# A change to a kernel

A Trainium2 kernel in raw Bass. Each change is traced through the code before it is run; then its result is given, and at the end why.

## The inputs

The reference program's inputs, by name, type and shape:

~~~text
dense_ctx: float32 [2048, 16]
ids: int32 [2048, 24]
tbl_0: float32 [125000, 16]
tbl_1: float32 [125000, 16]
tbl_2: float32 [125000, 16]
tbl_3: float32 [1250, 16]
tbl_4: float32 [12500, 16]
tbl_5: float32 [1250, 16]
tbl_6: float32 [12500, 16]
tbl_7: float32 [125000, 16]
tbl_8: float32 [125000, 16]
tbl_9: float32 [1000, 16]
tbl_10: float32 [125000, 16]
tbl_11: float32 [1250, 16]
tbl_12: float32 [12500, 16]
tbl_13: float32 [125000, 16]
tbl_14: float32 [125000, 16]
tbl_15: float32 [125000, 16]
tbl_16: float32 [125000, 16]
tbl_17: float32 [12500, 16]
tbl_18: float32 [12500, 16]
tbl_19: float32 [1000, 16]
tbl_20: float32 [125000, 16]
tbl_21: float32 [12500, 16]
tbl_22: float32 [125000, 16]
tbl_23: float32 [1000, 16]
W_top1: float32 [208, 512]
b_top1: float32 [512]
W_top2: float32 [512, 256]
b_top2: float32 [256]
W_top3: float32 [256, 1]
L0_rec_W0: float32 [576, 64]
L0_rec_W1: float32 [1536, 64]
L0_rec_W2: float32 [1536, 64]
~~~

## The kernel

This version passes the check below.

~~~python
from contextlib import ExitStack
import concourse.bass as bass
from concourse import mybir
F32 = mybir.dt.float32
BF16 = mybir.dt.bfloat16
I32 = mybir.dt.int32
U32 = mybir.dt.uint32
ALU = mybir.AluOpType
ACT = mybir.ActivationFunctionType
AX = mybir.AxisListType
B, F, D, H, DENSE = 2048, 24, 16, 64, 16
T1, T2 = 512, 256
TB = 128
TILES = B // TB
PAIRS = 2 * TILES
PB = TB // 2
COLS = PB * D
BLK = COLS // 2
BB = BLK // D
CH = COLS // 128
CB = 128 // D
PARTS = 3
KX = PARTS * F
SH = F // 2 + 1
SHC = 5
L0_ROWS = [SHC * F, SHC * F, 2 * F + F // 2]
FC = F // 2
GF = FC + 1
FC_STEPS = FC // 2
WIDE = [(1, 3, 5), (0, 1, 3, 5)]
WIDE_AT = sorted({*WIDE[0], *WIDE[1]})
GP = 4
def spread_schedule():
    a = [("two", 0, i) for i in range(FC_STEPS)]
    b = [("two", 1, i) for i in range(FC_STEPS)]
    s = [("one", i) for i in range(3)]
    full = [a[0], a[1], s[0], a[2], a[3], s[1], a[4], a[5], s[2]] + b
    return full, s, a + b
FULL, FIRST, LAST = spread_schedule()
PER_SLOT = len(FULL)
SPREADS = PER_SLOT - len(WIDE[0] + WIDE[1])
NZ = 5
PICKS = [FC * 128, 3 * SHC * F, F, 128]
class Slot:
    def __init__(self, q, r, number=None):
        self.q, self.r = q, r
        n = number
        self.one = n is None or n < PAIRS
        self.two = n is None or 1 <= n <= PAIRS
        self.gram = n is None or 2 <= n
        self.steps = FULL if self.one and self.two else FIRST if self.one else LAST if self.two else []
        self.split = n != 0 and (r % 2 == 0 or n == 1) and (n is None or n <= PAIRS - 4)
        self.turn = r % 2 == 1 and (n is None or n <= PAIRS - 3)
        self.group_ends = self.gram and (r - 2) % GP == GP - 1
        self.number = n
        self.done = 0 if n == 0 else q * PER_SLOT - (PER_SLOT - 3)
        self.spreads_done = 0 if n == 0 else q * SPREADS - (SPREADS - 3)
        self.spread_at = [p for p, step in enumerate(self.steps) if step[0] == "one" or step[2] not in WIDE[step[1]]]
    def nth(self, pos):
        return self.done + (pos + 1)
    def nth_of(self, *step):
        return self.nth(self.steps.index(step))
    def nth_spread(self, pos):
        return self.spreads_done + (self.spread_at.index(pos) + 1)
    def place(self, pos):
        return (self.spread_at.index(pos) + (self.number != 0)) % 2
    def buffer(self, pos):
        return (pos + (3 if self.number != 0 else 0)) % NZ
assert PER_SLOT % NZ == 0 and SPREADS % 2 == 0
def tower(nc, x):
    with ExitStack() as ctx:
        def sb(name, shape, dt=F32):
            return ctx.enter_context(nc.sbuf_tensor(name, shape, dt))
        def sem(name):
            return ctx.enter_context(nc.semaphore(name))
        w0a = sb("w0a", [SHC * F, 3, H])
        w0b = sb("w0b", [SHC * F, 3, H])
        w1 = sb("w1", [128, FC, H])
        w2 = sb("w2", [128, FC, H])
        wt1a = sb("wt1a", [2 * H, T1])
        wt1b = sb("wt1b", [H + DENSE, T1])
        wt2 = sb("wt2", [128, T1 // 128, T2])
        wt3 = sb("wt3", [128, T2 // 128])
        bt1 = sb("bt1", [128, T1 // 128])
        bt2 = sb("bt2", [128, T2 // 128])
        picks = sb("picks", [128, sum(PICKS)], BF16)
        at = [sum(PICKS[:n]) for n in range(len(PICKS) + 1)]
        spread_two = picks[0:KX, at[0]:at[1]].rearrange("k (c m) -> k c m", c=FC)
        spread_one = picks[0:KX, at[1]:at[2]].rearrange("k (c m) -> k c m", c=3)
        collect = picks[0:KX, at[2]:at[3]]
        ident = picks[:, at[3]:at[4]]
        fold = sb("fold", [128, H])
        own_row = sb("own_row", [128, CB])
        idx = sb("idx", [128, 2, F], I32)
        emb = sb("emb", [TB, 2, F, D])
        rest = sb("rest", [TB, F, D])
        parts = sb("parts", [TB, D, PARTS, F], BF16)
        x0s = sb("x0s", [KX, 2, TB * D], BF16)
        rep = sb("rep", [SHC * F, 2, COLS])
        prod = sb("prod", [128, NZ, 2, BLK])
        x1 = sb("x1", [128, 2, COLS])
        x2 = sb("x2", [128, COLS])
        x2t = sb("x2t", [128, CH, H])
        x0t = sb("x0t", [128, 2, CH, F])
        diag = sb("diag", [128, 2, CH, CB, 1 + F])
        sum1 = sb("sum1", [128, PAIRS * BB])
        gram = sb("gram", [128, GF, GP * PB])
        wide = sb("wide", [128, 2, len(WIDE_AT), 2, COLS])
        z12 = sb("z12", [2 * H, B])
        z0d = sb("z0d", [H + DENSE, B])
        h1 = [x1[:].rearrange("p a c -> p (a c)"),
              diag[:].rearrange("p a c b f -> p (a c b f)")[:, 0:4 * 512]]
        h2 = [x2[:, :], sb("h2b", [128, 1024])[:, :]] + [prod[:, n].rearrange("p b c -> p (b c)") for n in range(2)]
        y = sb("y", [128, 512])
        ps = [ctx.enter_context(nc.psum_tensor(f"spread{i}", [128, 2, BLK], F32)) for i in range(2)]
        acc1 = ctx.enter_context(nc.psum_tensor("acc1", [128, BLK], F32))
        acc2 = ctx.enter_context(nc.psum_tensor("acc2", [128, BLK], F32))
        misc = [ctx.enter_context(nc.psum_tensor(f"misc{i}", [128, BLK], F32)) for i in range(2)]
        weights_in = sem("weights_in")
        ids_in = [sem(f"ids_in{i}") for i in range(2)]
        gathered = [sem(f"gathered{i}") for i in range(2)]
        stored = sem("stored")
        w0_zeroed, w0_summed = sem("w0_zeroed"), sem("w0_summed")
        diag_ones, picks_done = sem("diag_ones"), sem("picks_done")
        hi_done, rest_done, mid_done, lo_done = sem("hi_done"), sem("rest_done"), sem("mid_done"), sem("lo_done")
        turned, turn_copied = sem("turned"), sem("turn_copied")
        rep_in = [sem(f"rep_in{i}") for i in range(2)]
        spread = sem("spread")
        multiplied = sem("multiplied")
        contracted = sem("contracted")
        acc1_summed, x1_copied, x2_copied = sem("acc1_summed"), sem("x1_copied"), sem("x2_copied")
        x0t_ready, x0t_copied = sem("x0t_ready"), sem("x0t_copied")
        diag_done = sem("diag_done")
        x2t_ready, x2t_copied = sem("x2t_ready"), sem("x2t_copied")
        gram_ready, gram_copied = sem("gram_ready"), sem("gram_copied")
        out2_ready, z12_copied, z0_copied = sem("out2_ready"), sem("z12_copied"), sem("z0_copied")
        x0_stored = sem("x0_stored")
        wide_in = [sem(f"wide_in{i}") for i in range(2)]
        mm1_ready, h1_done = sem("mm1_ready"), sem("h1_done")
        mm2_ready, h2_done = sem("mm2_ready"), sem("h2_done")
        mm3_ready, y_done = sem("mm3_ready"), sem("y_done")
        picks_f32 = prod[:].rearrange("p a b c -> p (a b c)")[:, 0:sum(PICKS)]
        loads = [
            (picks_f32, x["picks"]), (fold[:, :], x["fold"]), (own_row[:, :], x["own_row"]),
        ]
        w0s = x["w0_lower"].shape[0]
        loads += [(w0a[0:SHC * F, c, :], x["w0_upper"][c * SHC * F:(c + 1) * SHC * F, :]) for c in range(2)]
        loads += [(w0a[0:L0_ROWS[2], 2, :], x["w0_upper"][2 * SHC * F:w0s + F, :])]
        loads += [(w0b[F:SHC * F, 0, :], x["w0_lower"][0:(SHC - 1) * F, :]),
                  (w0b[0:SHC * F, 1, :], x["w0_lower"][(SHC - 1) * F:(2 * SHC - 1) * F, :]),
                  (w0b[0:L0_ROWS[2], 2, :], x["w0_lower"][(2 * SHC - 1) * F:w0s, :])]
        loads += [(w1[:, :, :], x["w1"].rearrange("(c p) o -> p c o", p=128))]
        loads += [(w2[:, :, :], x["w2"].rearrange("(c p) o -> p c o", p=128))]
        loads += [(wt1a[:, :], x["wt1"][H:3 * H, :]), (wt1b[0:H, :], x["wt1"][0:H, :]),
                  (wt1b[H:H + DENSE, :], x["wt1"][3 * H:3 * H + DENSE, :]),
                  (z0d[H:H + DENSE, :], x["dense_t"]), (wt2[:, :, :], x["wt2"].rearrange("(c p) n -> p c n", p=128)),
                  (wt3[:, :], x["wt3"]), (bt1[:, :], x["bt1"]), (bt2[:, :], x["bt2"])]
        ALL_LOADED = 16 * len(loads)
        def gathers_of(tile):
            return 16 * F * (tile // 2 + 1)
        def wide_loads(p):
            return 16 * 2 * len(WIDE_AT) * (p // 2 + 1)
        def rep_loads(p):
            return 16 * SHC * (p // 2 + 1)
        block = ctx.enter_context(nc.Block())
        @block.sync
        def _(sp):
            def fetch_ids(s, tile, before):
                sp.wait_ge(gathered[s], before)
                sp.dma_start(idx[:, s, :], x["ids"][bass.ds(tile * TB, TB), :]).then_inc(ids_in[s], 16)
            def store_x0(s, tile, gathered_value):
                sp.wait_ge(gathered[s], gathered_value)
                sp.dma_start(x["x0_rows"].rearrange("f (b d) -> b f d", d=D)[bass.ds(tile * TB, TB)], emb[:, s])\
                  .then_inc(x0_stored, 16)
                sp.wait_ge(x0_stored, tile * 16 + 16)
            def load_rep(p, parity):
                for k in range(SHC):
                    sp.dma_start(rep[k * F:(k + 1) * F, parity, :], x["x0_rows"][:, bass.ds(p * COLS, COLS)])\
                      .then_inc(rep_in[parity], 16)
            def load_wide(p, parity):
                rows = x["x0_rows"].rearrange("(i k h) n -> h i k n", k=2, h=2)
                for n, i in enumerate(WIDE_AT):
                    blocks = [blk for blk in range(2) if i in WIDE[blk]]
                    first, cols = blocks[0] * BLK, len(blocks) * BLK
                    for half in range(2):
                        src = rows[half, i:i + 1, :, bass.ds(p * COLS + first, cols)].broadcast_to([H, 2, cols])
                        sp.dma_start(wide[H * half:H * half + H, parity, n, :, first:first + cols], src)\
                          .then_inc(wide_in[parity], 16)
            for t in range(2):
                sp.dma_start(idx[:, t, :], x["ids"][t * TB:(t + 1) * TB, :]).then_inc(ids_in[t], 16)
            for dst, src in loads:
                sp.dma_start(dst, src).then_inc(weights_in, 16)
            store_x0(0, 0, gathers_of(0))
            load_rep(0, 0)
            fetch_ids(0, 2, gathers_of(0))
            load_rep(1, 1)
            load_wide(0, 0)
            load_wide(1, 1)
            store_x0(1, 1, gathers_of(1))
            sp.wait_ge(multiplied, 3)
            load_rep(2, 0)
            fetch_ids(1, 3, gathers_of(1))
            def slot_loads(p, r, tile, gathered_value, ids, last):
                sp.wait_ge(multiplied, p * PER_SLOT - (PER_SLOT - 3))
                load_wide(p, r % 2)
                if tile is not None:
                    s = (r // 2 + 1) % 2
                    store_x0(s, tile, gathered_value)
                if not last:
                    load_rep(p + 1, (r + 1) % 2)
                if ids:
                    fetch_ids(s, tile + 2, gathered_value)
            with sp.Fori(0, (PAIRS - 8) // 4) as i:
                for j in range(4):
                    odd = j % 2 == 1
                    slot_loads(i * 4 + (2 + j), (2 + j) % 4, i * 2 + (3 + j) // 2 if odd else None,
                               i * (16 * F) + 16 * F * ((3 + j) // 4 + 1), odd, False)
            for p in range(PAIRS - 6, PAIRS):
                tile = (p + 1) // 2 if p % 2 and p < PAIRS - 1 else None
                slot_loads(p, p % 4, tile, gathers_of(tile) if tile else None, False, p == PAIRS - 1)
            sp.wait_ge(y_done, 1)
            sp.dma_start(x["out"].rearrange("(n b) a -> n (b a)", n=4), y[0:128:32, :]).then_inc(stored, 16)
            sp.wait_ge(stored, 16)
        @block.gpsimd
        def _(pool):
            def gather(s, first, last):
                for f in range(first, last):
                    nc.gpsimd.indirect_dma_start(
                        out=emb[:, s, f, :], out_offset=None, in_=x["tables"][f],
                        in_offset=bass.IndirectOffsetOnAxis(ap=idx[:, s, f:f + 1].bitcast(U32), axis=0),
                    ).then_inc(gathered[s], 16)
            def diagonals(slot):
                q, s = slot.q, (slot.r - 1) % 2
                pool.wait_ge(x0t_copied, q)
                if slot.gram:
                    pool.wait_ge(gram_ready, q * 2 - 3)
                nc.gpsimd.tensor_tensor(
                    diag[:, s, :, :, 1:1 + F], x0t[:, s, :, :].unsqueeze(2).broadcast_to([128, CH, CB, F]),
                    own_row[:, :].unsqueeze(1).unsqueeze(3).broadcast_to([128, CH, CB, F]), ALU.mult,
                ).then_inc(diag_done, 1)
            for s in range(2):
                pool.wait_ge(ids_in[s], 16)
                gather(s, 0, F)
            pool.wait_ge(weights_in, ALL_LOADED)
            for s in range(2):
                nc.gpsimd.tensor_copy(diag[:, s, :, :, 0],
                                      own_row[:, :].unsqueeze(1).broadcast_to([128, CH, CB])).then_inc(diag_ones, 1)
            def slot_work(slot, fetch):
                s, half = slot.r // 2, slot.r % 2
                if fetch and half == 0:
                    if slot.number is None:
                        ids_value, rest_value = fetch
                    else:
                        t = slot.q // 2
                        ids_value, rest_value = 16 * ((t + 2) // 2 + 1), t + 1
                    pool.wait_ge(ids_in[s], ids_value)
                    pool.wait_ge(rest_done, rest_value)
                    pool.wait_ge(x0_stored, rest_value * 16)
                if slot.two:
                    diagonals(slot)
                if fetch:
                    gather(s, half * F // 2, (half + 1) * F // 2)
            slot_work(Slot(0, 0, 0), True)
            slot_work(Slot(1, 1, 1), True)
            with pool.Fori(0, (PAIRS - 8) // 4) as i:
                for j in range(4):
                    t0 = 1 + j // 2
                    slot_work(Slot(i * 4 + (2 + j), (2 + j) % 4),
                              (i * 16 + 16 * ((t0 + 2) // 2 + 1), i * 2 + (t0 + 1)))
            for n in range(PAIRS - 6, PAIRS + 1):
                slot_work(Slot(n, n % 4, n), n < PAIRS - 4)
        @block.scalar
        def _(act):
            copy = ACT.Copy
            def split_hi(s, gathered_value, turned_value):
                act.wait_ge(gathered[s], gathered_value)
                if turned_value is not None:
                    act.wait_ge(turned, turned_value)
                nc.scalar.activation(parts[:, :, 0, :].rearrange("p d f -> p f d"), emb[:, s, :, :], copy)\
                    .then_inc(hi_done, 1)
            def split_mid(rest_value):
                act.wait_ge(rest_done, rest_value)
                nc.scalar.activation(parts[:, :, 1, :].rearrange("p d f -> p f d"), rest[:, :, :], copy)\
                    .then_inc(mid_done, 1)
            def copy_turned(s, g, value):
                act.wait_ge(turned, value)
                nc.scalar.activation(
                    x0s[:, s, :].rearrange("k (b d) -> k d b", d=D)[:, g * 8:g * 8 + 8, :],
                    misc[g][0:KX, :].bitcast(BF16).rearrange("k (d b) -> k d b", b=TB), copy,
                ).then_inc(turn_copied, 1)
            def copy_x1(slot):
                act.wait_ge(acc1_summed, slot.q + 1)
                for blk in range(2):
                    for half in range(2):
                        c = nc.scalar.activation(x1[H * half:H * half + H, slot.r % 2, blk * BLK:(blk + 1) * BLK],
                                                 acc1[H * blk:H * blk + H, :], copy)
                c.then_inc(x1_copied, 1)
            def copy_x2(slot, blk):
                act.wait_ge(contracted, slot.nth_of("two", blk, FC_STEPS - 1))
                nc.scalar.activation(x2[:, blk * BLK:(blk + 1) * BLK], acc2[:, :], copy).then_inc(x2_copied, 1)
            def copy_gram(slot, part):
                q = slot.q
                act.wait_ge(gram_ready, q * 2 + (part - 3))
                cols = CH // 2 * CB
                first = (slot.r - 2) % GP * PB + part * cols
                nc.scalar.activation(
                    gram[:, :, first:first + cols].rearrange("p f (c b) -> p c b f", b=CB),
                    misc[part][:, 0:cols * GF].rearrange("p (c b f) -> p c b f", b=CB, f=GF), copy,
                ).then_inc(gram_copied, 1)
            def copy_sum1():
                z0 = z0d[0:H, :].rearrange("p (q k b) -> p k q b", k=2, b=BB)
                for k in range(2):
                    last = nc.scalar.activation(z0[:, k], sum1[H * k:H * k + H, :].rearrange("p (q b) -> p q b", b=BB), copy)
                last.then_inc(z0_copied, 1)
            def hidden1(nb):
                for m in range(T1 // 128):
                    n = nb * (T1 // 128) + m
                    act.wait_ge(mm1_ready, n + 1)
                    if m == 0 and nb >= 2:
                        act.wait_ge(mm2_ready, 2 * (nb - 1))
                    nc.scalar.activation(h1[nb % 2][:, m * 512:(m + 1) * 512], ps[n % 2][:, 0, :], ACT.Relu,
                                         bias=bt1[:, m:m + 1]).then_inc(h1_done, 1)
            def copy_out2(g):
                act.wait_ge(out2_ready, g + 1)
                for k in range(2):
                    half = GP * PB // 2
                    nc.scalar.activation(z12[H:2 * H, bass.ds(g * (GP * PB) + k * half, half)],
                                         misc[0][H * k:H * k + H, 0:half], copy)
                nc.scalar.activation(z12[0:H, bass.ds(g * (GP * PB), GP * PB)], gram[0:H, 0, :], copy)\
                    .then_inc(z12_copied, 1)
            def slot_work(slot, gathered_value, group):
                q, r = slot.q, slot.r
                tile_s = (1 if slot.number == 1 else r // 2 + 1) % 2
                if slot.split:
                    T = 1 if slot.number == 1 else None
                    split_hi(tile_s, gathered_value, 2 if T else q + 2)
                if slot.two:
                    act.wait_ge(x0t_ready, q)
                    if slot.number != 1:
                        act.wait_ge(diag_done, q - 1)
                    nc.scalar.activation(x0t[:, (r - 1) % 2, :, :], misc[0][:, 0:CH * F].rearrange("p (c f) -> p c f", f=F),
                                         copy).then_inc(x0t_copied, 1)
                if slot.gram:
                    act.wait_ge(x2t_ready, q - 1)
                    nc.scalar.activation(x2t[:, :, :], misc[1][:, :].rearrange("p (c o) -> p c o", o=H), copy)\
                        .then_inc(x2t_copied, 1)
                    if not slot.two:
                        hidden1(0)
                    copy_gram(slot, 0)
                if slot.split:
                    split_mid(2 if slot.number == 1 else T_of(slot))
                if slot.gram:
                    copy_gram(slot, 1)
                if slot.turn:
                    copy_turned(((r + 1) // 2) % 2, 0, q + 2)
                    copy_turned(((r + 1) // 2) % 2, 1, q + 3)
                if slot.two:
                    copy_x2(slot, 0)
                if slot.one:
                    copy_x1(slot)
                if slot.gram and not slot.two:
                    hidden1(1)
                if slot.group_ends:
                    copy_out2(group)
                if slot.two:
                    copy_x2(slot, 1)
            def T_of(slot):
                return slot.half + 2 if slot.half is not None else slot.q // 2 + 2
            act.wait_ge(weights_in, ALL_LOADED)
            nc.scalar.activation(picks[:, :], picks_f32, copy).then_inc(picks_done, 1)
            split_hi(0, gathers_of(0), None)
            split_mid(1)
            copy_turned(0, 0, 1)
            copy_turned(0, 1, 2)
            for n in (0, 1):
                slot = Slot(n, n, n)
                slot.half = None
                slot_work(slot, gathers_of(1), None)
            with act.Fori(0, (PAIRS - 4) // 4) as i:
                for j in range(4):
                    slot = Slot(i * 4 + (2 + j), (2 + j) % 4)
                    slot.half = i * 2 + (1 + j // 2)
                    slot_work(slot, i * (16 * F) + 16 * F * ((2 + j // 2) // 2 + 1), i)
            for n in range(PAIRS - 2, PAIRS + 2):
                slot = Slot(n, n % 4, n)
                slot.half = None
                slot_work(slot, None, PAIRS // GP - 1)
                if n == PAIRS:
                    copy_sum1()
            hidden1(2)
            hidden1(3)
        @block.vector
        def _(dve):
            def split_rest(s, hi_value):
                dve.wait_ge(hi_done, hi_value)
                nc.vector.tensor_tensor(rest[:, :, :], emb[:, s, :, :], parts[:, :, 0, :].rearrange("p d f -> p f d"),
                                        ALU.subtract).then_inc(rest_done, 1)
            def split_lo(mid_value):
                dve.wait_ge(mid_done, mid_value)
                nc.vector.tensor_tensor(parts[:, :, 2, :].rearrange("p d f -> p f d"), rest[:, :, :],
                                        parts[:, :, 1, :].rearrange("p d f -> p f d"), ALU.subtract)\
                    .then_inc(lo_done, 1)
            def product(slot, pos, step):
                nth = slot.nth(pos)
                if slot.number is None or nth - NZ > 0:
                    dve.wait_ge(contracted, nth - NZ)
                through_psum = pos in slot.spread_at
                if through_psum:
                    dve.wait_ge(spread, slot.nth_spread(pos))
                    src = ps[slot.place(pos)]
                dst = prod[:, slot.buffer(pos)]
                if step[0] == "one":
                    if step[1] == 0:
                        dve.wait_ge(rep_in[slot.r % 2], slot.rep_value)
                    rows = L0_ROWS[step[1]]
                    nc.vector.tensor_tensor(dst[0:rows].rearrange("p a c -> p (a c)"), src[0:rows].rearrange("p a c -> p (a c)"),
                                            rep[0:rows, slot.r % 2, :], ALU.mult).then_inc(multiplied, 1)
                else:
                    _, blk, i = step
                    if i == 0 and blk == 0:
                        dve.wait_ge(x1_copied, slot.q)
                    if not through_psum:
                        if i == WIDE[0][0] and blk == 0:
                            dve.wait_ge(wide_in[(slot.r - 1) % 2], slot.wide_value)
                        src = wide[:, (slot.r - 1) % 2, WIDE_AT.index(i), :, blk * BLK:(blk + 1) * BLK]
                    xx = x1[:, (slot.r - 1) % 2, blk * BLK:(blk + 1) * BLK].unsqueeze(1).broadcast_to([128, 2, BLK])
                    nc.vector.tensor_tensor(dst, src[:, :, :], xx, ALU.mult).then_inc(multiplied, 1)
            def sum_x1(slot):
                dve.wait_ge(contracted, slot.nth_of("one", 2))
                nc.vector.tensor_reduce(sum1[:, bass.ds(slot.q * BB, BB)], acc1[:, :].rearrange("p (b d) -> p b d", d=D),
                                        AX.X, ALU.add).then_inc(acc1_summed, 1)
            def slot_work(slot):
                T = None
                for pos, step in enumerate(slot.steps):
                    product(slot, pos, step)
                    if slot.split and pos == 2:
                        split_rest(slot.split_s, slot.split_value)
                    if slot.split and pos == 6:
                        split_lo(slot.split_value)
                    if slot.one and pos == (10 if slot.steps is FULL else 2):
                        sum_x1(slot)
            nc.vector.memset(w0b[0:F, 0, :], 0.0).then_inc(w0_zeroed, 1)
            dve.wait_ge(weights_in, ALL_LOADED)
            dve.wait_ge(w0_zeroed, 1)
            nc.vector.tensor_tensor(w0a[:, 0:2, :], w0a[:, 0:2, :], w0b[:, 0:2, :], ALU.add).then_inc(w0_summed, 1)
            nc.vector.tensor_tensor(w0a[0:L0_ROWS[2], 2, :], w0a[0:L0_ROWS[2], 2, :], w0b[0:L0_ROWS[2], 2, :], ALU.add)\
                .then_inc(w0_summed, 1)
            split_rest(0, 1)
            split_lo(1)
            for n in (0, 1):
                slot = Slot(n, n, n)
                slot.split_s, slot.split_value, slot.wide_value = 1, 2, wide_loads(0)
                slot.rep_value = rep_loads(n)
                slot_work(slot)
            with dve.Fori(0, (PAIRS - 4) // 4) as i:
                for j in range(4):
                    slot = Slot(i * 4 + (2 + j), (2 + j) % 4)
                    slot.split_s = (j // 2) % 2
                    slot.split_value = i * 2 + (3 + j // 2)
                    slot.wide_value = i * (2 * wide_loads(0)) + wide_loads(1 + j)
                    slot.rep_value = i * (2 * rep_loads(0)) + rep_loads(2 + j)
                    slot_work(slot)
            for n in range(PAIRS - 2, PAIRS + 2):
                slot = Slot(n, n % 4, n)
                slot.wide_value, slot.rep_value = wide_loads(n - 1), rep_loads(n)
                slot_work(slot)
            for nb in range(4):
                for m in range(2):
                    dve.wait_ge(mm2_ready, 2 * nb + m + 1)
                    nc.vector.tensor_scalar(h2[nb][:, m * 512:(m + 1) * 512], ps[m][:, 1, :], bt2[:, m:m + 1], 0.0,
                                            ALU.add, ALU.max).then_inc(h2_done, 1)
            dve.wait_ge(mm3_ready, 1)
            nc.vector.tensor_copy(y[:, :], acc1[:, :]).then_inc(y_done, 1)
        @block.tensor
        def _(pe):
            def turn(s_group, value):
                g = s_group
                if g == 0:
                    pe.wait_ge(lo_done, value)
                dst = misc[g][0:KX, :].bitcast(BF16)
                for k in range(8):
                    m = nc.tensor.transpose(dst[:, k * TB:(k + 1) * TB],
                                            parts[:, g * 8 + k, :, :].rearrange("b p f -> b (p f)"), ident[:, :])
                m.then_inc(turned, 1)
            def spread_into(slot, pos):
                step = slot.steps[pos]
                dst = ps[slot.place(pos)]
                if step[0] == "two":
                    _, blk, i = step
                    r = (slot.r - 1) % 4
                    base = (r % 2) * COLS + blk * BLK
                    for k in range(2):
                        m = nc.tensor.matmul(dst[:, k, :], spread_two[:, 2 * i + k, :],
                                             x0s[:, r // 2, base:base + BLK], start=True, stop=True)
                    m.then_inc(spread, 1)
                    return
                c, rows = step[1], L0_ROWS[step[1]]
                if c == 0 and slot.r % 2 == 0:
                    pe.wait_ge(turn_copied, slot.q + 2)
                base = (slot.r % 2) * COLS
                for blk in range(2):
                    m = nc.tensor.matmul(dst[0:rows, blk, :], spread_one[:, c, 0:rows],
                                         x0s[:, slot.r // 2, base + blk * BLK:base + (blk + 1) * BLK], start=True, stop=True)
                m.then_inc(spread, 1)
            def contract(slot, pos):
                step, z = slot.steps[pos], prod[:, slot.buffer(pos)]
                if step[0] == "one":
                    c, rows = step[1], L0_ROWS[step[1]]
                    if c == 0 and (slot.number is None or slot.number > 0):
                        pe.wait_ge(x1_copied, slot.q)
                    for blk in range(2):
                        m = nc.tensor.matmul(acc1[H * blk:H * blk + H, :], w0a[0:rows, c, :], z[0:rows, blk, :],
                                             start=c == 0, stop=c == 2)
                    m.then_inc(contracted, 1)
                    return
                _, blk, i = step
                if i == 0 and (blk == 1 or slot.number != 1):
                    pe.wait_ge(x2_copied, slot.q * 2 + (blk - 2))
                for k in range(2):
                    m = nc.tensor.matmul(acc2[H * k:H * k + H, :], w1[:, 2 * i + k, :], z[:, k, :],
                                         start=i == 0, stop=i == FC_STEPS - 1)
                m.then_inc(contracted, 1)
            def gram_before(slot):
                return slot.number >= PAIRS if slot.number is not None and slot.r % 2 == 0 else slot.r % 2 == 1 and slot.number != 1
            def collect_x0t(slot):
                r = (slot.r - 1) % 4
                if gram_before(slot):
                    pe.wait_ge(gram_copied, slot.q * 2 - 5)
                for c in range(CH):
                    base = (r % 2) * COLS + c * 128
                    m = nc.tensor.matmul(misc[0][:, c * F:(c + 1) * F], x0s[:, r // 2, base:base + 128], collect[:, :],
                                         start=True, stop=True)
                m.then_inc(x0t_ready, 1)
            def turn_x2(slot, blk):
                q = slot.q
                pe.wait_ge(x2_copied, q * 2 + (blk - 3))
                if blk == 0 and gram_before(slot):
                    pe.wait_ge(gram_copied, q * 2 - 4)
                half = CH // 2
                for c in range(blk * half, (blk + 1) * half):
                    m = nc.tensor.matmul(misc[1][:, c * H:(c + 1) * H], x2[:, c * 128:(c + 1) * 128], fold[:, :],
                                         start=True, stop=True)
                if blk == 1:
                    m.then_inc(x2t_ready, 1)
            def gram_of(slot, part):
                q, s = slot.q, slot.r % 2
                if part == 0:
                    pe.wait_ge(x2t_copied, q - 1)
                    pe.wait_ge(diag_done, q - 1)
                    if slot.two:
                        pe.wait_ge(x0t_copied, q)
                    else:
                        pe.wait_ge(gram_copied, q * 2 - 5)
                width = CB * GF
                for c in range(CH // 2):
                    for odd in range(2):
                        ch = part * (CH // 2) + c
                        m = nc.tensor.matmul(misc[part][H * odd:H * odd + H, c * width:(c + 1) * width], x2t[:, ch, :],
                                             diag[:, s, ch, :, FC * odd:FC * odd + GF], start=True, stop=True)
                m.then_inc(gram_ready, 1)
            def sum_group(slot):
                pe.wait_ge(gram_copied, slot.q * 2 - 2)
                if slot.turn:
                    pe.wait_ge(turn_copied, slot.q + 2)
                half = GP * PB // 2
                for c in range(FC):
                    for k in range(2):
                        m = nc.tensor.matmul(misc[0][H * k:H * k + H, 0:half], w2[:, c, :],
                                             gram[:, 1 + c, k * half:(k + 1) * half], start=c == 0, stop=c == FC - 1)
                m.then_inc(out2_ready, 1)
            def layer1(nb):
                if nb == 0:
                    pe.wait_ge(z0_copied, 1)
                if nb == 3:
                    pe.wait_ge(z12_copied, PAIRS // GP)
                cols = slice(nb * 512, (nb + 1) * 512)
                for m_ in range(4):
                    n = nb * 4 + m_
                    if n >= 2:
                        pe.wait_ge(h1_done, n - 1)
                    nc.tensor.matmul(ps[n % 2][:, 0, :], wt1a[:, m_ * 128:(m_ + 1) * 128], z12[:, cols], start=True, stop=False)
                    nc.tensor.matmul(ps[n % 2][:, 0, :], wt1b[:, m_ * 128:(m_ + 1) * 128], z0d[:, cols], start=False, stop=True)\
                        .then_inc(mm1_ready, 1)
            def slot_work(slot, after, lo_value, group=None):
                q = slot.q
                count = len(slot.steps)
                for pos in range(max(count, 1)):
                    if slot.steps:
                        pe.wait_ge(multiplied, slot.nth(pos))
                        if pos in slot.spread_at:
                            ahead = slot.spread_at.index(pos) + 2
                            if ahead < len(slot.spread_at):
                                spread_into(slot, slot.spread_at[ahead])
                            elif after.steps:
                                spread_into(after, after.spread_at[ahead - len(slot.spread_at)])
                        contract(slot, pos)
                    if pos == 0 and slot.two:
                        collect_x0t(slot)
                    if pos == 0 and slot.gram:
                        turn_x2(slot, 0)
                    if slot.gram and pos == (1 if count else 0):
                        turn_x2(slot, 1)
                        if not count:
                            layer1(0)
                    if slot.gram and pos == (3 if count else 0):
                        gram_of(slot, 0)
                    if slot.gram and pos == (4 if count else 0):
                        gram_of(slot, 1)
                        if not count:
                            layer1(1)
                    if slot.turn and pos == (7 if slot.number == 1 else 6):
                        if slot.gram:
                            pe.wait_ge(gram_copied, q * 2 - 3)
                        else:
                            pe.wait_ge(x0t_copied, q)
                        turn(0, lo_value)
                    if slot.turn and pos == (8 if slot.number == 1 else 7):
                        if slot.gram:
                            pe.wait_ge(gram_copied, q * 2 - 2)
                        turn(1, None)
                    if slot.group_ends and pos == (11 if count else 0):
                        sum_group(slot)
                    if slot.group_ends and count and pos == count - 1:
                        pe.wait_ge(z12_copied, group + 1)
            pe.wait_ge(weights_in, ALL_LOADED)
            pe.wait_ge(picks_done, 1)
            turn(0, 1)
            turn(1, None)
            pe.wait_ge(turn_copied, 2)
            first, second = Slot(0, 0, 0), Slot(1, 1, 1)
            spread_into(first, 0)
            spread_into(first, 1)
            pe.wait_ge(w0_summed, 2)
            slot_work(first, second, None)
            slot_work(second, Slot(2, 2, 2), 2)
            with pe.Fori(0, (PAIRS - 4) // 4) as i:
                for j in range(4):
                    slot_work(Slot(i * 4 + (2 + j), (2 + j) % 4), Slot(i * 4 + (3 + j), (3 + j) % 4),
                              i * 2 + ((3 + j) // 2 + 1), i)
            for n in range(PAIRS - 2, PAIRS + 2):
                slot_work(Slot(n, n % 4, n), Slot(n + 1, (n + 1) % 4, n + 1), None, PAIRS // GP - 1)
            def layer2(nb):
                pe.wait_ge(h1_done, 4 * nb + 4)
                if nb > 0:
                    pe.wait_ge(h2_done, 2 * nb)
                for m_ in range(2):
                    for k in range(4):
                        m = nc.tensor.matmul(ps[m_][:, 1, :], wt2[:, k, m_ * 128:(m_ + 1) * 128],
                                             h1[nb % 2][:, k * 512:(k + 1) * 512], start=k == 0, stop=k == 3)
                    m.then_inc(mm2_ready, 1)
            for nb in range(4):
                layer2(nb)
                if nb + 2 < 4:
                    layer1(nb + 2)
            pe.wait_ge(h2_done, 8)
            for k in range(2):
                for nb in range(4):
                    m = nc.tensor.matmul(acc1[32 * nb:32 * nb + 32, :], wt3[:, k:k + 1].broadcast_to([128, 32]),
                                         h2[nb][:, k * 512:(k + 1) * 512], start=k == 0, stop=k == 1)
            m.then_inc(mm3_ready, 1)
def selections(np):
    row_f = np.arange(KX) % F
    two = row_f[:, None, None] == (2 * np.arange(FC)[:, None] + np.arange(128)[None, :] // H)[None]
    m = np.arange(SHC * F)
    fields = [(m % F + SHC * c + m // F) % F for c in range(3)]
    one = np.stack([row_f[:, None] == f[None, :] for f in fields], axis=1)
    order = list(range(0, F, 2)) + list(range(1, F, 2))
    picks = np.zeros((128, sum(PICKS)), np.float32)
    picks[0:KX, 0:-128] = np.concatenate(
        [two.reshape(KX, -1), one.reshape(KX, -1), row_f[:, None] == np.array(order)[None, :]], axis=1)
    picks[:, -128:] = np.eye(128)
    own_row = np.zeros((128, CB), np.float32)
    own_row[:] = np.arange(128)[:, None] // D == np.arange(CB)[None, :]
    return {"picks": picks, "fold": np.concatenate([np.eye(H, dtype=np.float32)] * (128 // H)), "own_row": own_row}
def unordered_pairs():
    upper, lower = [], []
    for k in range(SH):
        for f in range(F if k < SH - 1 else F // 2):
            g = (f + k) % F
            upper.append(f * F + g)
            if k:
                lower.append(g * F + f)
    return upper, lower
def kernel(**inputs):
    import numpy as np
    import concourse.bacc as bacc
    from concourse.bass_utils import run_bass_kernel_spmd
    upper, lower = unordered_pairs()
    w0 = np.asarray(inputs["L0_rec_W0"])
    arrays = {
        "dense_t": np.ascontiguousarray(np.asarray(inputs["dense_ctx"]).T), "ids": inputs["ids"],
        "w0_upper": np.ascontiguousarray(w0[upper]), "w0_lower": np.ascontiguousarray(w0[lower]),
        "w1": inputs["L0_rec_W1"], "w2": inputs["L0_rec_W2"], "wt1": inputs["W_top1"], "wt2": inputs["W_top2"],
        "wt3": inputs["W_top3"].reshape(-1, 128).T, "bt1": inputs["b_top1"].reshape(-1, 128).T,
        "bt2": inputs["b_top2"].reshape(-1, 128).T,
    } | {f"table{f}": inputs[f"tbl_{f}"] for f in range(F)}
    arrays = {n: np.ascontiguousarray(a) for n, a in arrays.items()} | selections(np)
    nc = bacc.Bacc("TRN2", target_bir_lowering=False, num_devices=1)
    aps = {n: nc.dram_tensor(f"in_{n}", a.shape, mybir.dt.from_np(a.dtype), kind="ExternalInput").ap()
           for n, a in arrays.items()}
    aps["tables"] = [aps.pop(f"table{f}") for f in range(F)]
    aps["x0_rows"] = nc.dram_tensor("x0_rows", (F, B * D), F32, kind="Internal").ap()
    aps["out"] = nc.dram_tensor("out", (B, 1), F32, kind="ExternalOutput").ap()
    tower(nc, aps)
    r = run_bass_kernel_spmd(nc, [{f"in_{n}": a for n, a in arrays.items()}], core_ids=[0])
    return r.results[0]["out"]
~~~

## The check

Each version is built for the chip and then run in the instruction-level simulator with its race detector on. The run must end, and the outputs must be finite and agree with the reference within bounds. A version can fail by a data race, a semaphore race, a deadlock, NaN or inf, wrong values, a read of memory that it has not written, or a refusal by the build. The simulator fills memory that was never written with NaN and refuses most reads of bytes that still belong to an earlier tile. The race detector takes semaphore waits and drains, with what follows from them, as order. Queue order serves between TensorE's matmuls and transposes, except in the row-tile case below; on another engine it does not order a compute instruction's write after an earlier compute instruction's read, whatever the distance. It also counts as data races, when nothing orders them, two engines on one PSUM bank and 32-partition quadrant, reads included; two matmuls from different row tiles of one tiling mode into one bank and quadrant; and two Pool instructions in which different Q7 cores both read or both write the same 16 partitions, the cores being counted from each operand's start partition. A wait on an engine's compute instruction covers its earlier compute instructions. Most reads of SBUF or PSUM bytes last written under another tensor's name are refused, padding included.

## Change 1, to the kernel above

~~~diff
--- before.py
+++ after.py
@@ -27,18 +27,19 @@
 FC = F // 2
 GF = FC + 1
 FC_STEPS = FC // 2
-WIDE = [(1, 3, 5), (0, 1, 3, 5)]
+WIDE = [(1, 3, 4, 5), (1, 3, 5)]
 WIDE_AT = sorted({*WIDE[0], *WIDE[1]})
 GP = 4
 def spread_schedule():
-    a = [("two", 0, i) for i in range(FC_STEPS)]
-    b = [("two", 1, i) for i in range(FC_STEPS)]
+    a, b = [[("two", blk, i) for i in (0, 1, 2, 3, 4, 5)] for blk in range(2)]
     s = [("one", i) for i in range(3)]
-    full = [a[0], a[1], s[0], a[2], a[3], s[1], a[4], a[5], s[2]] + b
-    return full, s, a + b
+    full = [a[0], a[1], s[0], a[3], a[2], a[4], s[1], a[5], s[2], b[1], b[0], b[3], b[2], b[5], b[4]]
+    return full, s, [step for step in full if step[0] == "two"]
 FULL, FIRST, LAST = spread_schedule()
 PER_SLOT = len(FULL)
 SPREADS = PER_SLOT - len(WIDE[0] + WIDE[1])
+SUM_AT = 11
+LAG = 1
 NZ = 5
 PICKS = [FC * 128, 3 * SHC * F, F, 128]
 class Slot:
@@ -58,8 +59,8 @@
         self.spread_at = [p for p, step in enumerate(self.steps) if step[0] == "one" or step[2] not in WIDE[step[1]]]
     def nth(self, pos):
         return self.done + (pos + 1)
-    def nth_of(self, *step):
-        return self.nth(self.steps.index(step))
+    def of(self, *kind):
+        return [p for p, step in enumerate(self.steps) if step[:len(kind)] == kind]
     def nth_spread(self, pos):
         return self.spreads_done + (self.spread_at.index(pos) + 1)
     def place(self, pos):
@@ -296,7 +297,7 @@
                                                  acc1[H * blk:H * blk + H, :], copy)
                 c.then_inc(x1_copied, 1)
             def copy_x2(slot, blk):
-                act.wait_ge(contracted, slot.nth_of("two", blk, FC_STEPS - 1))
+                act.wait_ge(contracted, slot.nth(slot.of("two", blk)[-1]))
                 nc.scalar.activation(x2[:, blk * BLK:(blk + 1) * BLK], acc2[:, :], copy).then_inc(x2_copied, 1)
             def copy_gram(slot, part):
                 q = slot.q
@@ -417,16 +418,16 @@
                                             rep[0:rows, slot.r % 2, :], ALU.mult).then_inc(multiplied, 1)
                 else:
                     _, blk, i = step
-                    if i == 0 and blk == 0:
+                    if pos == slot.of("two")[0]:
                         dve.wait_ge(x1_copied, slot.q)
                     if not through_psum:
-                        if i == WIDE[0][0] and blk == 0:
+                        if pos == min(set(slot.of("two")) - set(slot.spread_at)):
                             dve.wait_ge(wide_in[(slot.r - 1) % 2], slot.wide_value)
                         src = wide[:, (slot.r - 1) % 2, WIDE_AT.index(i), :, blk * BLK:(blk + 1) * BLK]
                     xx = x1[:, (slot.r - 1) % 2, blk * BLK:(blk + 1) * BLK].unsqueeze(1).broadcast_to([128, 2, BLK])
                     nc.vector.tensor_tensor(dst, src[:, :, :], xx, ALU.mult).then_inc(multiplied, 1)
             def sum_x1(slot):
-                dve.wait_ge(contracted, slot.nth_of("one", 2))
+                dve.wait_ge(contracted, slot.nth(slot.of("one")[-1]))
                 nc.vector.tensor_reduce(sum1[:, bass.ds(slot.q * BB, BB)], acc1[:, :].rearrange("p (b d) -> p b d", d=D),
                                         AX.X, ALU.add).then_inc(acc1_summed, 1)
             def slot_work(slot):
@@ -437,7 +438,7 @@
                         split_rest(slot.split_s, slot.split_value)
                     if slot.split and pos == 6:
                         split_lo(slot.split_value)
-                    if slot.one and pos == (10 if slot.steps is FULL else 2):
+                    if slot.one and pos == (SUM_AT if slot.steps is FULL else 2):
                         sum_x1(slot)
             nc.vector.memset(w0b[0:F, 0, :], 0.0).then_inc(w0_zeroed, 1)
             dve.wait_ge(weights_in, ALL_LOADED)
@@ -514,11 +515,12 @@
                     m.then_inc(contracted, 1)
                     return
                 _, blk, i = step
-                if i == 0 and (blk == 1 or slot.number != 1):
+                steps = slot.of("two", blk)
+                if pos == steps[0] and (blk == 1 or slot.number != 1):
                     pe.wait_ge(x2_copied, slot.q * 2 + (blk - 2))
                 for k in range(2):
                     m = nc.tensor.matmul(acc2[H * k:H * k + H, :], w1[:, 2 * i + k, :], z[:, k, :],
-                                         start=i == 0, stop=i == FC_STEPS - 1)
+                                         start=pos == steps[0], stop=pos == steps[-1])
                 m.then_inc(contracted, 1)
             def gram_before(slot):
                 return slot.number >= PAIRS if slot.number is not None and slot.r % 2 == 0 else slot.r % 2 == 1 and slot.number != 1
@@ -581,7 +583,7 @@
                     nc.tensor.matmul(ps[n % 2][:, 0, :], wt1a[:, m_ * 128:(m_ + 1) * 128], z12[:, cols], start=True, stop=False)
                     nc.tensor.matmul(ps[n % 2][:, 0, :], wt1b[:, m_ * 128:(m_ + 1) * 128], z0d[:, cols], start=False, stop=True)\
                         .then_inc(mm1_ready, 1)
-            def slot_work(slot, after, lo_value, group=None):
+            def slot_work(before, slot, after, lo_value, group=None):
                 q = slot.q
                 count = len(slot.steps)
                 for pos in range(max(count, 1)):
@@ -593,7 +595,11 @@
                                 spread_into(slot, slot.spread_at[ahead])
                             elif after.steps:
                                 spread_into(after, after.spread_at[ahead - len(slot.spread_at)])
-                        contract(slot, pos)
+                    if pos < LAG and before is not None:
+                        for late in ([pos] if count else range(LAG)):
+                            contract(before, len(before.steps) - LAG + late)
+                    if LAG <= pos < count:
+                        contract(slot, pos - LAG)
                     if pos == 0 and slot.two:
                         collect_x0t(slot)
                     if pos == 0 and slot.gram:
@@ -631,14 +637,14 @@
             spread_into(first, 0)
             spread_into(first, 1)
             pe.wait_ge(w0_summed, 2)
-            slot_work(first, second, None)
-            slot_work(second, Slot(2, 2, 2), 2)
+            slot_work(None, first, second, None)
+            slot_work(first, second, Slot(2, 2, 2), 2)
             with pe.Fori(0, (PAIRS - 4) // 4) as i:
                 for j in range(4):
-                    slot_work(Slot(i * 4 + (2 + j), (2 + j) % 4), Slot(i * 4 + (3 + j), (3 + j) % 4),
+                    slot_work(Slot(i * 4 + (1 + j), (1 + j) % 4), Slot(i * 4 + (2 + j), (2 + j) % 4), Slot(i * 4 + (3 + j), (3 + j) % 4),
                               i * 2 + ((3 + j) // 2 + 1), i)
             for n in range(PAIRS - 2, PAIRS + 2):
-                slot_work(Slot(n, n % 4, n), Slot(n + 1, (n + 1) % 4, n + 1), None, PAIRS // GP - 1)
+                slot_work(Slot(n - 1, (n - 1) % 4, n - 1), Slot(n, n % 4, n), Slot(n + 1, (n + 1) % 4, n + 1), None, PAIRS // GP - 1)
             def layer2(nb):
                 pe.wait_ge(h1_done, 4 * nb + 4)
                 if nb > 0:
~~~

### Trace

1. The hunks in order.
 - Constants: `WIDE` becomes `[(1, 3, 4, 5), (1, 3, 5)]`; `FULL` and `LAST` are reordered; `SUM_AT = 11` and `LAG = 1` are new. Touches `wide`, `ps`, `prod` indices.
 - `Slot.of` replaces `nth_of`.
 - `copy_x2`: the wait on `contracted` uses the last step of the block.
 - `product`: the places of the `x1_copied` and `wide_in` waits.
 - `sum_x1`: its wait on `contracted`.
 - Vector `slot_work`: position 11 for `FULL`, 2 otherwise.
 - `contract`: start/stop flags and the `x2_copied` wait by position (acc2).
 - Tensor `slot_work`: a `before` argument; contraction runs one position late.
 - Call sites pass `before`.

2. Constants. The steps are a0 a1 s0 a3 a2 a4 s1 a5 s2 b1 b0 b3 b2 b5 b4, so `PER_SLOT` = 15. `WIDE` has 7 entries, so `SPREADS` = 8. The assert holds: 15 % 5 = 0 and 8 is even. `spread_at` for `FULL` is 0, 2, 4, 6, 8, 10, 12, 14, which is 8 entries. `LAST` is a0 a1 a3 a2 a4 a5 b1 b0 b3 b2 b5 b4; its spreads sit at 0, 3, 7, 9, 11. Slot 1 has `done` = 15 − 12 = 3 and `spreads_done` = 8 − 5 = 3, matching the three steps of slot 0. The numbering agrees.

3. Wide tiles. Is any part of `wide` read that is not loaded? `WIDE_AT` is [1, 3, 4, 5], four entries as before, so the tensor size and `wide_loads` are unchanged. For i = 4, `blocks` = [0], so columns 0 to BLK−1 are loaded; the only reader is a4, block 0. For 1, 3 and 5 both blocks are loaded and read. The first wide step of a slot is a1 at position 1, which is `min(set(of two) − spread_at)`, and it carries the `wide_in` wait. This closes. The reload side: `slot_loads` for p waits for `multiplied` ≥ 15p − 12, the end of slot p − 1, whose wide reads were of pair p − 2, the same parity. Closed.

4. Product buffers. Does `prod` get overwritten before the late contraction? `product` waits for `contracted` ≥ nth − 5 before it writes buffer (nth − 1) % 5, whose last reader is contraction nth − 5. Contractions remain in schedule order, so the count still names the right step. Closed by that wait.

5. PSUM spreads. At a spread position the Tensor queue waits for `multiplied` ≥ nth(pos), then writes the spread two ahead, into the same `place`. The product that read it has finished. Unchanged by the lag.

6. acc2 and the reordered flags. b1 is now the first step of block 1: `pos == steps[0]` gives start at position 9 and the wait `x2_copied` ≥ 2q − 1; b4 at 14 gives stop. In the a block, a0 starts and a5 stops. `copy_x2(slot, 0)` waits for nth(7), and `copy_x2(slot, 1)` for nth(14). Group order and waits agree.

7. Lagged contraction, first trips. Tensor side, `slot_work(None, first, second, None)` with 3 steps:
 - pos 0: `pe.wait_ge(multiplied, slot.nth(pos))` with 1; `before` is None; `LAG <= 0` is false; no contraction.
 - pos 1: waits for 2, then contract(first, 0); `contracted` becomes 1.
 - pos 2: waits for 3, then contract(first, 1); `contracted` becomes 2.
 The third contraction, s2 of slot 0, moves to `slot_work(first, second, ...)`, pos 0, as `contract(before, len(before.steps) - LAG + late)` = contract(first, 2). That line stands after `pe.wait_ge(multiplied, slot.nth(pos))`, where slot 1 has nth(0) = 3 + 1 = 4. So the increment of `contracted` to 3 requires `multiplied` = 4.

8. The Vector side of the same place. Slot 0 has `one` true and `two` false (1 <= 0 fails), so `steps` is `FIRST`, not `FULL`. `slot_work` issues products 1, 2, 3 (`nth - NZ` is not positive for a numbered slot, so no `contracted` wait), then at pos 2 `if slot.one and pos == (SUM_AT if slot.steps is FULL else 2)` calls `sum_x1`. Its first line is `dve.wait_ge(contracted, slot.nth(slot.of("one")[-1]))`; `of("one")` is [0, 1, 2], nth(2) = 0 + 3, so it waits for 3. Only after that does the Vector program reach slot 1, whose product at pos 0 would raise `multiplied` to 4.

9. Is there another way out? `multiplied` is incremented only in `product`, on Vector, in program order; the Vector queue is strict FIFO by the Trainium skill's PSUM page, and a wait in front holds what follows. `contracted` is incremented only in `contract`, on Tensor, which stands at the wait for 4. So Vector waits for `contracted` = 3 with 2 reached, and Tensor waits for `multiplied` = 4 with 3 reached. Even without the queue order, slot 1's a0 product needs `dve.wait_ge(x1_copied, 1)`, which needs `copy_x1`, which needs `acc1_summed` ≥ 1, which needs that same `sum_x1`. The cycle closes twice.

10. Do both engines arrive there? Before it, Vector needs `weights_in`, `w0_zeroed`, `hi_done` and `mid_done` for the first split, then `spread` ≥ 1, 2, 3 and `rep_in`. Tensor issues spreads 1 and 2 ahead of the slot and the third at slot 0, pos 0 (`ahead` = 2 < 3). At slot 0, pos 1 and 2, `spread_into(after, ...)` issues slot 1's first two spreads: a0 needs nothing from `turn_copied`, as only c == 0 of an even slot waits; position 2 of slot 1 is s0, with `r` = 1, no wait. `rep_in` for pair 0 comes from `load_rep(0, 0)`, which depends only on the first gather and store. Nothing here depends on the missing contraction, so every schedule arrives.

11. A steady slot, for the remaining places. In `FULL`, `sum_x1` runs after product 11 and waits for contraction of position 8, issued at Tensor position 9 after `multiplied` nth(9), already produced. That does not block. b4's contraction is issued at the next slot's pos 0, after that slot's a0 product, which needs `x1_copied` ≥ q + 1; `copy_x1` stands before `copy_x2(slot, 1)` on Scalar, so no cycle appears there. `turn_x2(slot, 1)` at pos 1 waits for the second half of x2, whose contraction is already issued at pos 0. At slot 33, with no steps, `range(LAG)` issues the last contraction of slot 32 without a new product. The slot-0 tail is the only place where the sum has no later product to push the late contraction out.

12. Weighing. Slices, counts, buffers and flags agree with the new order, operands keep their legal memories, and nothing executed up to slot 0 suggests an earlier race or unwritten read. The decisive fault is steps 7 to 9: slot 0's sum waits for contraction 3, which is placed behind product 4, which is placed behind the sum. It needs no particular timing. The forecast is a deadlock near the start, with `contracted` at 2 and `multiplied` at 3.

Verdict before the run: it deadlocks (chance of passing: 2 in 100).

### Result

The version deadlocked.

~~~text
DeadlockException: Deadlock detected!
simulate(): machine quiescent with 46 timeline(s) still parked — deadlock:
  core 0 I-1044: parked on SemWait { wait: SyncWait { sync_type: semaphore, id: 121, ant_name: Some("acc1_summed"), wait_mode: sem_ge_imm, wait_value: Some(1), wait_reg: None }, receive_overhead_ns: 8 }
  core 0 I-1379: parked on SemWait { wait: SyncWait { sync_type: semaphore, id: 120, ant_name: Some("contracted"), wait_mode: sem_ge_imm, wait_value: Some(3), wait_reg: None }, receive_overhead_ns: 7 }
  core 0 I-2035: parked on SemWait { wait: SyncWait { sync_type: semaphore, id: 119, ant_name: Some("multiplied"), wait_mode: sem_ge_imm, wait_value: Some(4), wait_reg: None }, receive_overhead_ns: 29 }
[cut]
~~~

## Trying a fix

Steps 7 to 9 found it: `sum_x1` of slot 0 parks on `contracted` 3, the Tensor queue on `multiplied` 4, `copy_x1` on `acc1_summed` 1. Slot 0 must issue its last contraction itself, once; 43 parked timelines are cut.

~~~diff
--- before.py
+++ after.py
@@ -601,4 +601,7 @@
                     if LAG <= pos < count:
                         contract(slot, pos - LAG)
+                    if slot.steps is FIRST and pos == count - 1:
+                        for late in range(LAG):
+                            contract(slot, count - LAG + late)
                     if pos == 0 and slot.two:
                         collect_x0t(slot)
@@ -639,5 +642,5 @@
             pe.wait_ge(w0_summed, 2)
             slot_work(None, first, second, None)
-            slot_work(first, second, Slot(2, 2, 2), 2)
+            slot_work(None, second, Slot(2, 2, 2), 2)
             with pe.Fori(0, (PAIRS - 4) // 4) as i:
                 for j in range(4):
~~~

After `multiplied` 3, slot 0 issues contractions 2 and 3, so `sum_x1` can run and product 4 can follow. Passing None to slot 1 prevents a repeated contraction, so the count and the `prod` order stay right. Later slots keep the lag; their sums at position 11 need only position 8. The risk is a fault that the early stop hid in the reordered acc2 steps or the tail at slots 32 and 33; their waits recount correctly. Chance of passing: 92 in 100.

The patched version passed the check.

The pass confirms that the cycle was the fault and that no fault hidden behind it fails the check; the patched version was not run on a chip. The patch cures the fault: slot 0 issues its third contraction before its sum needs it, and slot 1 does not repeat it. It gives up the lag only for that contraction. Neither hunk was tested alone. The code shows no other place to mend.

## Why change 1 failed

The deciding rule comes from the code: a count cannot be reached when its increment waits for something queued behind the waiter. Before the change, `contract(slot, pos)` ran at its own position, so slot 0's third contraction stood ahead of the wait for slot 1's first product. A chip would hang too (not run): the Trainium skill's page on debugging hangs names unsatisfiable semaphore waits as a cause.

The trace in hindsight. The forecast was right. Step 8 decided it, by noting that slot 0's steps are `FIRST`, so `sum_x1` follows product 3; steps 7 and 9 supply the other half. These three hold on a recount.

The deadlock settles that Vector and Tensor got as far as step 10 said. Steps 3 to 6 and 11 mostly concern code that the failing run did not reach. The patched version runs through that code with the lag, the new step order and the new `WIDE` in place, and its pass agrees with them, though it does not prove each argument. The trace named no second fault, and none showed.

To carry over. When work on one engine is delayed behind the next item's wait, take each kind of slot, the shortest included, and check that whatever waits for a delayed increment does not itself come, by queue order or through other waits, before the work that releases it.
